# A change to a kernel

A Trainium2 kernel in raw Bass. Each change is traced through the code before it is run; then its result is given, and at the end why.

## The inputs

From the reference program:

~~~python
kernel_name = 'mk_prb_d2_jaxref_r8_e03c52'
~~~

The reference program's inputs, by name, type and shape:

~~~text
L0_attn_x: float32 [8, 512, 128]
L0_attn_W_q: float32 [128, 128]
L0_attn_W_dkv: float32 [128, 32]
L0_attn_W_uk: float32 [32, 128]
L0_attn_W_uv: float32 [32, 128]
L0_attn_W_o: float32 [128, 128]
L0_attn_ln_gamma: float32 [32]
L0_attn_ln_beta: float32 [32]
L0_ffn_Wg: float32 [128, 8]
L0_ffn_bg: float32 [8]
L0_ffn_W1: float32 [8, 128, 512]
L0_ffn_b1: float32 [8, 512]
L0_ffn_W2: float32 [8, 512, 128]
L0_ffn_b2: float32 [8, 128]
L1_attn_cons_vec: float32 [16]
L1_attn_Wq: float32 [128, 128]
L1_attn_bq: float32 [128]
L1_attn_Wk: float32 [128, 128]
L1_attn_bk: float32 [128]
L1_attn_Wv: float32 [128, 128]
L1_attn_bv: float32 [128]
L1_attn_cg_W: float32 [128, 16]
L1_attn_cg_b: float32 [16]
L1_attn_am_W: float32 [16, 16]
L1_attn_am_b: float32 [16]
L1_attn_ca_Win: float32 [128, 384]
L1_attn_ca_bin: float32 [384]
L1_attn_ca_Wout: float32 [128, 128]
L1_attn_ca_bout: float32 [128]
L1_attn_mc_Win: float32 [128, 384]
L1_attn_mc_bin: float32 [384]
L1_attn_mc_Wout: float32 [128, 128]
L1_attn_mc_bout: float32 [128]
L1_attn_Wo: float32 [128, 128]
L1_attn_bo: float32 [128]
L1_ffn_w1_w: float32 [512, 128]
L1_ffn_w1_s: float32 [512]
L1_ffn_w2_w: float32 [512, 128]
L1_ffn_w2_s: float32 [512]
L1_ffn_h1_w: float32 [512, 512]
L1_ffn_h1_s: float32 [512]
L1_ffn_h2_w: float32 [512, 512]
L1_ffn_h2_s: float32 [512]
L1_ffn_w3_w: float32 [128, 512]
L1_ffn_w3_s: float32 [128]
~~~

## The kernel

This version passes the check below. Parts that the changes do not touch are left out, as marked.

~~~python
from contextlib import ExitStack
from dataclasses import dataclass
import numpy as np
import concourse.bass as bass
from concourse import mybir
P = 128
F32 = mybir.dt.float32
I32, U32 = mybir.dt.int32, mybir.dt.uint32
F16 = mybir.dt.float16
BF16 = mybir.dt.bfloat16
ACT = mybir.ActivationFunctionType
ALU = mybir.AluOpType
AX = mybir.AxisListType
B, T, D = 8, 512, 128
NC = T // P
NH, HD = 16, 8
NG, GH = 4, 4
MH, MD = 4, 32
E, HC = 8, 4
LAT = 32
# ... lines 21 to 23 left out
WIDE = [("l0_q", 128), ("l0_qr", 128), ("l0_o", 128), ("l1_q", 128), ("l1_k", 128), ("l1_v", 128),
# ... lines 25 to 30 left out
CONST = [("ident", 128), ("mask", 128), ("tri", E * E), ("cos", T), ("sin", T), ("steps", 4), ("tile", 16)]
# ... lines 32 to 34 left out
    at, out = 0, {}
# ... lines 36 to 39 left out
def constants():
    ident = np.eye(P, dtype=np.float32)
# ... lines 42 to 44 left out
    tri = np.broadcast_to((e[None, :] < e[:, None]).astype(np.float32).reshape(1, E * E), (P, E * E))
# ... lines 46 to 51 left out
    steps = np.broadcast_to(128 * np.arange(4), (P, 4))
    tile = np.broadcast_to(np.arange(16), (P, 16))
    return np.ascontiguousarray(np.concatenate([ident, mask, tri, cos_rows, sin_rows, steps, tile], axis=1), dtype=np.float32)
S = 80
LAG = 15
LG = LAT + E
# ... lines 58 to 68 stand in the diff
    b: int
    gr: int
    start: int
    n: int
    main: int
# ... lines 74 to 81 stand in the diff
    for start, kind, b, gr in every:
        main = main_kind(kind)
        out.append(Group(kind, b, gr, start, len(out), mains if main else -1, -1 if main else mixes))
        mains, mixes = mains + main, mixes + (not main)
    return out
AT = {"l1_split": 14, "x_load": -59, "x_stat": -50, "x_root": -49, "x_norm": -48, "xT0": -39, "xT0_out": -38, "xr_hi": -43,
      "xr_lo": -42, "lat": -36, "lat_stat": -36, "lat_root": -34, "lat_norm": -33, "latT": -33, "latT_out": -32, "q0": -34,
      "q0_out": -33, "q0r": -32, "q0r_out": -31, "q0_sum": -30, "q0_send": -27, "k0": -19, "k0_out": -18, "k0r": -16,
      "k0r_out": -15, "k0_sum": -15, "k0_send": -12, "rank0": -35, "rank1": -32, "rank2": -33, "gex": -33, "gates": -29,
      "pos": -29, "starts": -27, "slots": -25, "addresses": -25, "pick": -10, "v0a": 3, "v0a_out": 4, "v0b": 30,
# ... lines 92 to 106 left out
AT.update({("up", i): at for i, at in enumerate((9, 12, 13, 16, 17, 20, 22, 24, 25, 29, 30, 32, 34, 35, 38), 0)})
AT.update({("down", i): at for i, at in enumerate((13, 15, 17, 19, 21, 23, 25, 27, 31, 32, 33, 35, 37, 39, 42), 0)})
AT.update({("wup", i): at for i, at in enumerate((5, 7, 7, 10, 12, 15, 17, 19, 21, 25, 25, 25, 29, 31, 33), 0)})
AT.update({("wdn", i): at for i, at in enumerate((9, 11, 13, 15, 17, 19, 21, 23, 25, 27, 29, 31, 33, 35, 37), 0)})
AT.update({("scatter", i): at for i, at in enumerate((-16, -15, -16, -15), 0)})
AT.update({("gather", i): at for i, at in enumerate((45, 46, 48, 49), 0)})
AT.update({("xg_load", i): at for i, at in enumerate((-5, -4, 7, 19), 0)})
AT.update({("xg", i): at for i, at in enumerate((7, 15, 23, 31), 0)})
AT.update({("xg_out", i): at for i, at in enumerate((7, 15, 23, 31), 0)})
AT.update({("y_out", i): at for i, at in enumerate((19, 28, 36, 42), 0)})
# ... lines 117 to 123 stand in the diff
AT.update({("load", i): at for i, at in enumerate((1, 14, 25), 4)})
AT.update({("fa", i): at for i, at in enumerate((133, 135, 137, 139), 0)})
AT.update({("silu", i): at for i, at in enumerate((134, 136, 138, 141), 0)})
AT.update({("fb", i): at for i, at in enumerate((134, 136, 138, 141), 0)})
AT.update({("glu", i): at for i, at in enumerate((135, 137, 139, 142), 0)})
AT.update({("glu_low", i): at for i, at in enumerate((136, 138, 140, 143), 0)})
AT.update({("g1", i): at for i, at in enumerate((142, 145, 147, 149), 0)})
AT.update({("hid1", i): at for i, at in enumerate((145, 147, 149, 151), 0)})
AT.update({("gelu1_hi", i): at for i, at in enumerate((152, 152, 152, 153), 0)})
AT.update({("gelu1_low", i): at for i, at in enumerate((153, 153, 153, 153), 0)})
# ... lines 134 to 137 left out
STAGE = {name: "front" for name in AT}
for name_ in AT:
    head = name_ if isinstance(name_, str) else name_[0]
    if head.split("_")[0] in ("x1", "xT1", "xl1", "cg", "mod", "q1", "k1", "caq", "cak") and not head.startswith("ca_"):
        STAGE[name_] = "prep"
    elif head.split("_")[0] in ("ca", "cav"):
        STAGE[name_] = "ca"
    elif head.split("_")[0] in ("v1", "bo"):
        STAGE[name_] = "mid"
    elif head in ("spread1", "h1", "h1_out"):
        STAGE[name_] = "last" if name_[1] == NG - 1 else "mid"
    elif head in ("back1", "ctx"):
        STAGE[name_] = "last"
    elif head.split("_")[0] in ("fa", "fb", "silu", "glu", "gelu1", "gelu2", "g1", "g2", "hid1", "hid2", "f3"):
# ... lines 152 to 160 stand in the diff
    elif head.startswith("rank") or head in ("gex", "gates", "pos", "starts", "slots", "addresses", "pick", "scatter") \
# ... lines 162 to 168 stand in the diff
    every = sorted([(first_time(name, b), i, name, b) for i, name in enumerate(names) for b in range(B)]
                   + [(at, i, name, b) for at, i, name, b in more], key=lambda e: e[:2])
    return {(name, b): n for n, (_, _, name, b) in enumerate(every)}
def batches(name):
    return (0,) if name[0] == "warm0" else (B - 1,) if name[0] == "warm1" else range(B)
DUE = {(time(name, b), name): b for name in AT for b in batches(name)}
def due(G, name):
    return DUE.get((G, name))
M_USES = (["v0a", "v0b", "wo0", "gT", "f3"] + [(f"h{L}", g) for g in range(NG) for L in range(2)]
          + ["back0", "back1", "cav", "ca_o", "mc_o", "mcq", "mck", "mcv", "wo1"])
# ... lines 179 to 187 left out
def build(nc, x_in, wide_in, lat_in, cols_in, rows_in, const_in, split_in, am_in, cons_in, b2_in, out):
    WIDE_AT, n_wide = places(WIDE)
# ... lines 190 to 193 left out
    L1_AT = WIDE_AT["l1_q"][0]
    n_l1 = WIDE_AT["ca_v"][1] - L1_AT
    GROUPS = groups_in_order()
    FIRST_G, LAST_G = time("x_load", 0) - 1, time("store", B - 1) + 1
    SETUP = time("xT0", 0) + 1
    UNIT = {g.start + j: (g, j) for g in GROUPS for j in range(8)}
    TRANS = {at + LAG: unit for at, unit in UNIT.items()}
    VALUE = {(g.n, c): g.start + 2 * c + LAG + 3 for g in GROUPS for c in range(NC)}
    VALUE_AT = {at: (GROUPS[n], c) for (n, c), at in VALUE.items()}
    COPY_AT = {VALUE[g.n, NC - 1] + 1: g for g in GROUPS}
    assert len(UNIT) == 8 * len(GROUPS)
    MAIN = {(g.kind, g.b, g.gr): g for g in GROUPS}
    MAINS = [g for g in GROUPS if g.main >= 0]
    MIXES = [g for g in GROUPS if g.mix >= 0]
    MBANK = numbered(M_USES, [(g.start + 10, 2.5, "mrow", g.n) for g in GROUPS])
    UBANK = numbered(U_USES)
    DENS = [(VALUE[g.n, NC - 1], 1.5, "den", g.n) for g in MIXES]
    NBANK = numbered(N_USES, DENS)
    BANK = {"m": MBANK, "u": UBANK, "n": NBANK}
    FULL = {"m": MBANK, "u": UBANK, "n": numbered([name for name in N_USES if name[0] != "y"], DENS)}
    QMAX, totals = {}, [0, 0]
    for g in GROUPS:
# ... lines 216 to 218 left out
    for at, name, w, b, n in sorted((time(at, b), name, w, b, n) for at, name, w, n in SPLITS for b in range(B)):
# ... lines 220 to 223 left out
    OLD, last = {}, {}
# ... lines 225 to 231 left out
    with ctx:
        def sb(name, shape, dt=F32):
            return ctx.enter_context(nc.sbuf_tensor(name, shape, dt))
        wide = sb("wide", [P, n_wide])
        pack = sb("pack", [P, T + 3 * 128])
        latT, latw = pack[0:LAT, 0:T], pack[0:LAT, T:T + 3 * 128]
        b2, gT = pack[32:64, 0:T], pack[32:64, T:T + P]
# ... lines 239 to 242 left out
        FIRST_F, _ = SPLIT_AT["F1"]
# ... lines 244 to 261 left out
        def V(name, i=0, n=P):
            a, _ = COLS_AT[name]
# ... lines 264 to 267 left out
        def C(name):
            a, b = CONST_AT[name]
            return const[:, a:b]
# ... lines 271 to 282 left out
        xr = sb("xr", [P, NC, 2, D], F16)
# ... lines 284 to 286 left out
        yg = sb("yg", [P, 2 * NC, D])
# ... lines 288 to 299 left out
        vp = sb("vp", [P, NC, NH, 32])
# ... lines 301 to 318 left out
        hh = sb("hh", [P, 2, T], F16)
        hl = sb("hl", [P, 2, T], F16)
        sel = sb("sel", [P, NC, E], F16)
        off = sb("off", [P, NC, E])
        prec = sb("prec", [P, P], F16)
        ones16 = sb("ones16", [P, P], F16)
# ... lines 325 to 341 stand in the diff
        wexp1 = nc.dram_tensor("wexp1", (E, P, 512 + HC), F32, kind="Internal").ap()
        wexp2 = nc.dram_tensor("wexp2", (E, P, 512), F32, kind="Internal").ap()
        xslots = nc.dram_tensor("xslots", (ROWS_X, 2 * D), F16, kind="Internal").ap()
        yslots = nc.dram_tensor("yslots", (ROWS_X, D), F32, kind="Internal").ap()
        relm = nc.dram_tensor("relm", (2, 2, 2, P, T), F16, kind="Internal").ap()
        psum = ctx.enter_context(nc.psum_tensor("banks", [P, 8, 512], F32))
        SCO, TRA, OUT, M, U, N = 0, 2, 4, 5, 6, 7
# ... lines 349 to 352 left out
        def sem(name):
            if name not in sems:
                sems[name] = ctx.enter_context(nc.semaphore(name))
            return sems[name]
        stage = probs[:, :, :, :].rearrange("p a g t -> p a (g t)")
# ... lines 358 to 392 left out
        def keys(g, c):
# ... lines 394 to 404 left out
        def full(engine, bank, name, b):
            engine.wait_ge(sem(f"{bank}_full"), FULL[bank][name, b] + 1)
        with nc.Block() as block:
            @block.tensor
            def _(pe):
# ... lines 410 to 416 left out
                def score(g, j):
                    c, pair = j // 2, j % 2
                    kw, _ = width(g, c)
                    if j == 0:
                        if main(g):
                            pe.wait_ge(sem(f"kq{g.gr}"), 32 * (g.main // NG + 1))
# ... lines 423 to 438 left out
                def trans(g, j):
                    c, pair = j // 2, j % 2
                    _, q0 = width(g, c)
                    if j == 0:
                        pe.wait_ge(sem(f"qmax{g.n % 2}"), QMAX[g.n])
                    for s in range(2):
                        h, tile = 2 * pair + s, 2 * (8 * g.n + j) + s
                        if tile >= 2:
                            pe.wait_ge(sem("exp"), tile - 1)
# ... lines 448 to 451 left out
                        mm(TRA + s, slice(q0, T), lhsT, rhs, True, True).then_inc(sem("trans"), 1)
                def value(g, c):
# ... lines 454 to 456 left out
                        pe.wait_ge(sem("exp"), GH * (NC * g.n + c + 1))
# ... lines 458 to 466 left out
                    _, q0 = width(g, c)
# ... lines 468 to 492 left out
                        last = nc.tensor.transpose(psum[:, bank, ch(c)], xn[:, c, :], C("ident"))
# ... lines 494 to 504 left out
                def opening(G):
# ... lines 506 to 509 left out
                    if (b := due(G, "lat")) is not None:
                        own("u", "lat", b)
                        taken(pe, "u", "xT0", b)
                        first, _ = WIDE_AT["dkv"]
# ... lines 514 to 536 left out
                def few_rows(G):
                    for k, name in enumerate(("k0", "k0r")):
                        if (b := due(G, name)) is not None:
                            taken(pe, "u", "latT", b)
                            own("n", name, b)
                            project(N, latw[:, 128 * k:128 * k + 128], latT[:, :]).then_inc(sem("n_full"), 1)
# ... lines 543 to 558 left out
                def few_cols(G):
                    if (u := UNIT.get(G - 10)) is not None and u[1] == 0:
                        max_rows(u[0])
                    if (b := due(G, "latT")) is not None:
                        own("u", "latT", b)
                        taken(pe, "u", "lat", b)
                        for c in range(NC):
                            last = nc.tensor.transpose(psum[0:LAT, U, ch(c)], latn[:, c, :], C("ident"))
                        last.then_inc(sem("u_full"), 1)
# ... lines 568 to 574 stand in the diff
                    own("n", "pos", b)
                    mm(N, slice(0, NC * E), prec[:, :], sel[:, :, :].rearrange("p c e -> p (c e)"), True, False)
                    for c in range(NC - 1):
                        mm(N, slice(E * (c + 1), NC * E), ones16[:, :], sel[:, c:c + 1, :].broadcast_to([P, NC - 1 - c, E]),
                           False, c == NC - 2)
                    for c in range(NC):
# ... lines 581 to 600 left out
                def down(b, t):
# ... lines 602 to 610 left out
                    last.then_inc(sem("down"), 1)
# ... lines 612 to 630 left out
                                    last = nc.tensor.transpose(psum[:, M, ch(c)], osb[:, g.main % 2, ch(c)], C("ident"))
# ... lines 632 to 640 left out
                def between(G):
                    if (b := due(G, "wo0")) is not None:
# ... lines 643 to 645 left out
                        pe.wait_ge(sem("scaled"), 2 * b + 2)
# ... lines 647 to 660 left out
                    if (b := due(G, "cav")) is not None:
                        own("m", "cav", b)
                        split_values(M, "ca_v").then_inc(sem("m_full"), 1)
# ... lines 664 to 685 left out
                def ffn(G, late):
# ... lines 687 to 706 left out
                def mixing(G):
                    for name in ("ca", "mc"):
                        if (b := due(G, f"{name}_o")) is not None:
                            pe.wait_ge(sem("oc"), OCS[f"{name}_mul", b] + 1)
                            own("m", f"{name}_o", b)
                            project(M, W(f"{name}_o"), oc[:, :]).then_inc(sem("m_full"), 1)
                    for name, w in (("mcq", "mc_q"), ("mck", "mc_k")):
                        if (b := due(G, name)) is not None:
                            taken(pe, "m", "back1", b)
                            own("m", name, b)
                            project(M, W(w), ctxT[:, b % 2, :]).then_inc(sem("m_full"), 1)
                    if (b := due(G, "mcv")) is not None:
                        own("m", "mcv", b)
                        values(M, ctxT[:, b % 2, :], W("mc_v")).then_inc(sem("m_full"), 1)
                    if (b := due(G, "wo1")) is not None:
                        pe.wait_ge(sem("ctx2"), b + 1)
                        own("m", "wo1", b)
                        values(M, ctxT[:, b % 2, :], W("l1_o")).then_inc(sem("m_full"), 1)
# ... lines 725 to 749 left out
            def _(dve):
                v = nc.vector
                count = [0]
                def link(ins):
                    count[0] += 1
                    ins.then_inc(sem("dve_chain"), 1)
                    dve.wait_ge(sem("dve_chain"), count[0])
                def reduce_unit(g, j):
                    c, pair = j // 2, j % 2
                    kw, _ = width(g, c)
# ... lines 760 to 771 left out
                def max_out(g):
# ... lines 773 to 775 left out
                    v.tensor_copy(mrow[:, g.n % 2, :], psum[0:GH * NC, M, 0:P]).then_inc(sem("m_taken"), 1)
                def norm_stats(src):
                    for c in range(NC):
                        ins = v.bn_stats(stats[:, c, :], src(c))
                    link(ins)
                    for c in range(NC):
                        ins = v.bn_aggr(mv[:, c, :], stats[:, c, :])
                    link(ins)
                    v.tensor_scalar(ve[:, :], mv[:, :, 1], EPS, None, ALU.add).then_inc(sem("ve"), 1)
                def normalise(b, tag):
                    dve.wait_ge(sem("rstd"), NORMS[f"{tag}_stat", b] + 1)
                    for c in range(NC):
                        ins = v.tensor_scalar(xn[:, c, :], xs[:, b % 4, c, :], mv[:, c, 0:1], rstd[:, c:c + 1],
                                              ALU.subtract, ALU.mult)
                    ins.then_inc(sem("xn"), 1)
                def turned(b, name, tmp, trig):
                    full(dve, "n", name, b)
                    v.tensor_tensor(out=tmp[:, :], in0=psum[:, N, :], in1=C(trig), op=ALU.mult).then_inc(sem("n_taken"), 1)
                def rank_parts(b, k):
# ... lines 795 to 803 stand in the diff
                        for c in range(NC):
                            ins = v.tensor_tensor(out=cmp2[:, c, :, :], in0=cmp2[:, c, :, :], in1=tri, op=ALU.mult)
# ... lines 806 to 813 stand in the diff
                            full(dve, "n", "pos", b - 1)
                        v.tensor_copy(sel[:, :, :], gates[:, :, :]).then_inc(sem("sel"), 1)
                        v.tensor_scalar(off[:, :, :], gates[:, :, :], -4096.0, 4096.0, ALU.mult, ALU.add)
                        link(v.tensor_reduce(gmax[:, :], lg[:, :, :], AX.X, ALU.max))
                        v.tensor_tensor(out=lg[:, :, :], in0=lg[:, :, :],
                                        in1=gmax[:, :].unsqueeze(2).broadcast_to([P, NC, E]),
                                        op=ALU.subtract).then_inc(sem("lg"), 1)
# ... lines 821 to 827 stand in the diff
                    link(v.tensor_reduce(till, cnt[:, :, :], AX.X, ALU.add))
                    link(v.tensor_tensor(out=cmp1[:, 0, :, :], in0=tri, in1=till.unsqueeze(1).broadcast_to([P, E, E]), op=ALU.mult))
                    link(v.tensor_reduce(begin[:, :], cmp1[:, 0, :, :], AX.X, ALU.add))
                def slots(b):
                    link(v.scalar_tensor_tensor(out=lead, in0=per_expert(begin[:, :]), scalar=float(P),
                                                in1=psum[:, N, 0:NC * E].rearrange("p (c e) -> p c e", e=E),
                                                op0=ALU.mult, op1=ALU.add))
                    link(v.tensor_tensor(out=till, in0=till, in1=begin[:, :], op=ALU.add))
                    v.tensor_tensor(out=first[:, 1, :, :], in0=lead, in1=off[:, :, :], op=ALU.subtract)
                    v.tensor_tensor(out=first[:, 0, :, :], in0=lead, in1=off[:, :, :], op=ALU.add)
                    v.tensor_tensor(out=late_f[:, :, :], in0=C("tile")[0:1, :].unsqueeze(2).broadcast_to([1, NT + 1, E - 1]),
                                    in1=till[0:1, 0:E - 1].unsqueeze(1).broadcast_to([1, NT + 1, E - 1]), op=ALU.is_ge) \
# ... lines 840 to 856 stand in the diff
                    link(ins)
# ... lines 858 to 868 stand in the diff
                    link(v.reciprocal(gsum[:, :], gsum[:, :]))
                    v.tensor_tensor(out=gates[:, :, :], in0=gates[:, :, :],
                                    in1=gsum[:, :].unsqueeze(2).broadcast_to([P, NC, E]), op=ALU.mult) \
                        .then_inc(sem("gates"), 1)
                def opening(G):
                    if (b := due(G, "x_stat")) is not None:
# ... lines 875 to 883 left out
                    if (b := due(G, "lat_norm")) is not None:
                        dve.wait_ge(sem("rstd"), NORMS["lat_stat", b] + 1)
                        for c in range(NC):
                            ins = v.tensor_scalar(latn[:, c, :], psum[:, U, LG * c:LG * c + LAT], mv[:, c, 0:1],
                                                  rstd[:, c:c + 1], ALU.subtract, ALU.mult)
                        ins.then_inc(sem("u_taken"), 1)
# ... lines 890 to 898 left out
                    if (b := due(G, "k0r_out")) is not None:
                        if b >= 2:
                            dve.wait_ge(sem("oc"), OCS["ca_mul", b - 2] + 1)
# ... lines 902 to 915 left out
                def experts(G):
                    for t in range(NT):
                        if (b := due(G - 1, ("up", t))) is not None:
                            n = NT * b + t
                            taken(dve, "u", ("up", t), b)
                            if n >= 2:
                                dve.wait_ge(sem("down"), n - 1)
                            v.tensor_copy(hh[:, n % 2, :], hm[:, n % 2, :]).then_inc(sem("hh"), 1)
# ... lines 924 to 934 left out
                def between(G):
                    if (b := due(G, "wo0_out")) is not None:
                        full(dve, "m", "wo0", b)
                        xf = xs[:, b % 4, :, :].rearrange("p c d -> p (c d)")
                        v.tensor_tensor(out=xf, in0=xf, in1=psum[:, M, :], op=ALU.add).then_inc(sem("m_taken"), 1)
# ... lines 940 to 944 left out
                    if (b := due(G, "q1_out")) is not None:
                        full(dve, "n", "q1", b)
                        dve.wait_ge(sem("mod"), b + 1)
                        sent, _ = SENT["q1", b]
                        if sent:
                            dve.wait_ge(sem("relay0"), sent)
                        v.scalar_tensor_tensor(out=w32[:, 0, :], in0=psum[:, N, :], scalar=V("bq"), in1=g_t[:, :],
                                               op0=ALU.add, op1=ALU.mult).then_inc(sem("n_taken"), 1)
# ... lines 953 to 957 left out
                    if (b := due(G, "v1_out")) is not None:
                        full(dve, "u", "v1", b)
                        for c in range(NC):
                            ins = v.tensor_tensor(out=vp[:, c, :, 0:HD],
                                                  in0=psum[:, U, ch(c)].rearrange("p (h d) -> p h d", d=HD),
                                                  in1=R("bv").rearrange("p (h d) -> p h d", d=HD), op=ALU.add)
                        ins.then_inc(sem("u_taken"), 1)
                def ffn_first(G):
                    for o in range(HC):
                        if (b := due(G, ("silu", o))) is not None:
                            dve.wait_ge(sem("tanh"), HC * b + o + 1)
                            v.scalar_tensor_tensor(out=g_t[:, :], in0=g_t[:, :], scalar=1.0, in1=psum[:, U, :],
                                                   op0=ALU.add, op1=ALU.mult).then_inc(sem("u_taken"), 1)
# ... lines 971 to 980 left out
                def ffn(G):
# ... lines 982 to 992 left out
                def mixing(G):
                    for kind in ("ca", "mc"):
                        for k in range(NC):
                            if (b := due(G - k, f"{kind}_div")) is not None:
# ... lines 997 to 1001 left out
                                ins = v.reciprocal(r_b[:, ch(k)], psum[:, N, ch(k)])
                                if k == NC - 1:
                                    ins.then_inc(sem("n_taken"), 1)
                                elif direct(g):
                                    ins.then_inc(sem("quarter"), 1)
                    if (b := due(G, "ctx")) is not None:
                        full(dve, "m", "back1", b)
                        taken(dve, "m", "ca_o", b)
                        v.scalar_tensor_tensor(out=ctxT[:, b % 2, :], in0=psum[:, M, :], scalar=1.0 - CAUSAL_W, in1=mixa[:, :],
                                               op0=ALU.mult, op1=ALU.add).then_inc(sem("m_taken"), 1)
# ... lines 1012 to 1016 left out
                    if (b := due(G, "ctx2")) is not None:
                        taken(dve, "m", "mc_o", b)
                        v.scalar_tensor_tensor(out=ctxT[:, b % 2, :], in0=ctxT[:, b % 2, :], scalar=1.0 - META_W, in1=r_b[:, :],
                                               op0=ALU.mult, op1=ALU.add).then_inc(sem("ctx2"), 1)
                    if (b := due(G, "wo1_out")) is not None:
# ... lines 1022 to 1024 left out
                        v.tensor_tensor(out=xf, in0=xf, in1=psum[:, M, :], op=ALU.add).then_inc(sem("m_taken"), 1)
                def set_up():
                    dve.wait_ge(sem("s_in"), 6 * 16)
                    dve.wait_ge(sem("s_const"), 16)
                    nc.vector.tensor_copy(ident16[:, :], C("ident"))
# ... lines 1030 to 1037 left out
                    nc.vector.tensor_tensor(out=r_a[:, 0:1], in0=V("cg_b"), in1=V("am_b"), op=ALU.add).then_inc(sem("s_set"), 1)
                    dve.wait_ge(sem("s_set"), 1)
                    dve.wait_ge(sem("s_am"), 1)
                    nc.vector.tensor_tensor(out=r_b[:, 0:1], in0=psum[:, 0, 0:1], in1=r_a[:, 0:1], op=ALU.add).then_inc(sem("s_set"), 1)
# ... lines 1042 to 1071 left out
            def _(act):
                a = nc.scalar
                def exp_unit(g, j):
                    c, pair = j // 2, j % 2
                    _, q0 = width(g, c)
# ... lines 1077 to 1079 left out
                    if old is not None:
                        before, k = old
                        if pair == 0:
                            act.wait_ge(sem("pv"), NC * before.n + k + 1)
                        if not main(before):
                            if k in (1, 2):
                                if not direct(before):
                                    act.wait_ge(sem("psums"), 4 * before.mix + 2 * k - 1 + pair)
                            elif pair == 0:
                                full(act, "n", "den", before.n)
                    for s in range(2):
                        act.wait_ge(sem("trans"), 2 * (8 * g.n + j) + s + 1)
                        a.activation(keys(g, c)[:, 2 * pair + s, q0:T], psum[:, TRA + s, q0:T],
                                     ACT.Exp, scale=SCALE[main(g)]).then_inc(sem("exp"), 1)
                def out_copy(g):
                    if main(g):
# ... lines 1096 to 1099 left out
                        a.activation(osb[:, g.main % 2, :], psum[:, OUT, :], ACT.Copy).then_inc(sem("out_taken"), 1)
                    else:
                        act.wait_ge(sem("pv"), NC * (g.n + 1))
                        a.activation(oc[:, :], psum[:, OUT, :], ACT.Copy).then_inc(sem("out_taken"), 1)
                def take_projection(b, name, bank, B_, w, bias):
                    full(act, bank, name, b)
                    sent, _ = SENT[name, b]
# ... lines 1107 to 1110 left out
                def opening(G):
                    if (b := due(G, "xT0_out")) is not None:
                        full(act, "u", "xT0", b)
                        a.activation(xT[:, :], psum[:, U, :], ACT.Copy).then_inc(sem("u_taken"), 1)
# ... lines 1115 to 1121 left out
                    if (b := due(G, "v0a_out")) is not None:
                        full(act, "m", "v0a", b)
                        for c in range(NC):
                            ins = a.activation(vp[:, c, 0:12, 0:HD], psum[:, M, P * c:P * c + 96].rearrange("p (h d) -> p h d", d=HD),
                                               ACT.Copy)
                        ins.then_inc(sem("m_taken"), 1)
                    if (b := due(G, "v0b_out")) is not None:
                        full(act, "m", "v0b", b)
                        for c in range(NC):
                            ins = a.activation(vp[:, c, 12:16, 0:HD], psum[:, M, 32 * c:32 * c + 32].rearrange("p (h d) -> p h d", d=HD),
                                               ACT.Copy)
                        ins.then_inc(sem("m_taken"), 1)
                def experts(G):
                    if (b := due(G, "xr_hi")) is not None:
# ... lines 1136 to 1138 left out
                        a.activation(xr[:, :, 0, :], xn[:, :, :], ACT.Copy).then_inc(sem("xr_hi"), 1)
# ... lines 1140 to 1148 left out
                    for t in range(NT):
                        if (b := due(G, ("up", t))) is not None:
                            n = NT * b + t
                            full(act, "u", ("up", t), b)
                            if n >= 2:
                                act.wait_ge(sem("h_lo"), n - 1)
                            bias = wt1[:, n % 3, 512:]
                            for hc in range(HC):
                                ins = a.activation(hm[:, n % 2, ch(hc)], psum[:, U, ch(hc)], ACT.Relu, bias=bias[:, hc:hc + 1])
                            ins.then_inc(sem("u_taken"), 1)
                    for k in range(2):
                        if (b := due(G, ("scale", k))) is not None:
# ... lines 1161 to 1167 stand in the diff
                            act.wait_ge(sem("down"), NT * b + 4 * q + tiles(q))
                            if b or q:
                                act.wait_ge(sem("y_in"), 16 * (NC * b + q))
                            a.activation(yv[:, 0:P * tiles(q)], psum[:, N, 0:P * tiles(q)], ACT.Copy).then_inc(sem("n_taken"), 1)
                def between(G):
                    if (b := due(G, "gT_out")) is not None:
                        full(act, "m", "gT", b)
                        a.activation(gT[:, :], psum[0:NC * E, M, 0:P], ACT.Copy).then_inc(sem("m_taken"), 1)
                    if (b := due(G, "back0_out")) is not None:
                        full(act, "m", "back0", b)
                        a.activation(oT[:, :], psum[:, M, :], ACT.Copy).then_inc(sem("m_taken"), 1)
                    if (b := due(G, "xT1_out")) is not None:
# ... lines 1180 to 1183 left out
                        a.activation(xh[:, :], psum[:, N, :], ACT.Copy).then_inc(sem("n_taken"), 1)
                    if (b := due(G, "cg_out")) is not None:
                        full(act, "n", "cg", b)
                        a.activation(g_t[:, :], psum[:, N, :], ACT.Tanh, scale=0.5, bias=mod_bias[:, :]).then_inc(sem("n_taken"), 1)
# ... lines 1188 to 1190 left out
                def ffn(G):
                    for o in range(HC):
                        if (b := due(G, ("fa", o))) is not None:
                            full(act, "u", ("fa", o), b)
                            a.activation(g_t[:, :], psum[:, U, :], ACT.Tanh, scale=half_s1[:, o:o + 1]).then_inc(sem("tanh"), 1)
                        if (b := due(G, ("glu", o))) is not None:
                            taken(act, "u", ("fb", o), b)
                            a.activation(h_hi[:, 0, o, :], h32[:, o, :], ACT.Copy).then_inc(sem("g_hi"), 1)
# ... lines 1199 to 1220 left out
                for G in range(FIRST_G, LAST_G):
# ... lines 1222 to 1224 left out
                    if G == time("l1_split", 0):
                        a.activation(l1_hi[:, :], wide[:, L1_AT:L1_AT + n_l1], ACT.Copy).then_inc(sem("l1_hi"), 1)
# ... lines 1227 to 1236 left out
                    for n, (at, w) in enumerate(LOADS):
                        if G == time(("split", n), 0):
                            act.wait_ge(sem(f"staged{n}"), 16)
                            a.activation(half(n, 0), staged(n), ACT.Copy).then_inc(sem("w_hi"), 1)
            @block.gpsimd
            def _(pool):
                zero = pool.to_reg(0.0)
                p_ = nc.gpsimd
                count = [0]
                def link(ins):
                    count[0] += 1
                    ins.then_inc(sem("pool_chain"), 1)
                    pool.wait_ge(sem("pool_chain"), count[0])
                def causal(g, c):
                    pool.wait_ge(sem("exp"), GH * (NC * g.n + c + 1))
# ... lines 1252 to 1257 left out
                def experts(G):
                    if (b := due(G, "xr_lo")) is not None:
                        pool.wait_ge(sem("xr_hi"), b + 1)
                        p_.tensor_tensor(out=xr[:, :, 1, :], in0=xn[:, :, :], in1=xr[:, :, 0, :], op=ALU.subtract).then_inc(sem("xr_lo"), 1)
                    for c in range(NC):
                        if (b := due(G, ("scatter", c))) is not None:
                            if c == 0:
                                pool.wait_ge(sem("xr_lo"), b + 1)
                                pool.wait_ge(sem("idx"), b + 1)
                                if b:
                                    pool.wait_ge(sem("xg0"), 32 * b)
                                    pool.wait_ge(sem("xg1"), 32 * b)
# ... lines 1270 to 1276 stand in the diff
                            n = NT * b + t
                            pool.wait_ge(sem("hh"), n + 1)
                            p_.tensor_tensor(out=hl[:, n % 2, :], in0=hm[:, n % 2, :], in1=hh[:, n % 2, :],
                                             op=ALU.subtract).then_inc(sem("h_lo"), 1)
                    for c in range(NC):
                        if (b := due(G, ("gather", c))) is not None:
                            if c == 0:
                                pool.wait_ge(sem("y_in"), 16 * NC * (b + 1))
                                if b:
# ... lines 1286 to 1292 stand in the diff
                    pool.wait_ge(sem("exp"), 2 * (8 * g.n + j) + 2)
                    if c == 1 and pair == 0:
                        pool.wait_ge(sem("pv"), NC * g.n + 1)
                    if c > 1:
                        pool.wait_ge(sem("psums"), 4 * g.mix + pair + 1)
                    p_.tensor_tensor(out=psums[:, hs, :], in0=psums[:, hs, :], in1=probs[:, c % 2, hs, :],
                                     op=ALU.add).then_inc(sem("psums"), 1)
                def norms(G):
                    for tag in ("x", "lat", "x1"):
                        if (b := due(G, f"{tag}_root")) is not None:
                            pool.wait_ge(sem("ve"), NORMS[f"{tag}_stat", b] + 1)
                            p_.tensor_tensor(out=rstd[:, :], in0=ve[:, :], in1=neghalf[:, :], op=ALU.pow).then_inc(sem("rstd"), 1)
                def splits(G):
                    if (b := due(G, "xl1")) is not None:
                        taken(pool, "n", "xT1", b)
                        p_.tensor_tensor(out=xl[:, :], in0=xT1, in1=xh[:, :], op=ALU.subtract).then_inc(sem("xl"), 1)
                    for name, w in (("q0", 0), ("k0", 1)):
                        if (b := due(G, f"{name}_sum")) is not None:
                            taken(pool, "n", f"{name}r", b)
                            sent, _ = SENT[name, b]
                            if sent:
                                pool.wait_ge(sem(f"relay{w}"), sent)
                            p_.tensor_tensor(out=w32[:, w, :], in0=r_a[:, :], in1=r_b[:, :], op=ALU.add).then_inc(sem("rope"), 1)
# ... lines 1316 to 1318 left out
                    if (b := due(G, "mod")) is not None:
                        taken(pool, "n", "cg", b)
                        p_.tensor_scalar(g_t[:, :], g_t[:, :], 0.5, 0.5, ALU.mult, ALU.add).then_inc(sem("mod"), 1)
# ... lines 1322 to 1329 left out
                def ffn(G):
# ... lines 1331 to 1336 left out
                    if (b := due(G, "bo")) is not None:
                        pool.wait_ge(sem("xn"), XNS["x1_norm", b] + 1)
                        p_.tensor_tensor(out=xs[:, b % 4, :, :], in0=xs[:, b % 4, :, :],
                                         in1=R("bo").unsqueeze(1).broadcast_to([P, NC, D]), op=ALU.add).then_inc(sem("x_bo"), 1)
                    if (b := due(G, "f3_add")) is not None:
# ... lines 1342 to 1344 left out
                        p_.tensor_tensor(out=xf, in0=xf, in1=r_a[:, :], op=ALU.add).then_inc(sem("x_ffn"), 1)
                def mixing(G):
                    for kind in ("ca", "mc"):
                        if (b := due(G, f"{kind}_mul")) is not None:
# ... lines 1349 to 1356 left out
                            p_.tensor_tensor(out=oc[:, left], in0=oc[:, left], in1=r_b[:, left], op=ALU.mult).then_inc(sem("oc"), 1)
                p_.memset(pack[:, 0:T], 0.0).then_inc(sem("s_zero"), 1)
                p_.memset(kp[:, :, :], 0.0).then_inc(sem("s_zero"), 1)
                p_.memset(vp[:, :, :, :], 0.0).then_inc(sem("s_zero"), 1)
                pool.wait_ge(sem("s_zero"), 3)
                p_.memset(vp[:, :, :, HD:HD + 1], 1.0).then_inc(sem("s_zero"), 1)
# ... lines 1363 to 1380 left out
            def _(sp):
# ... lines 1382 to 1389 left out
                def send_q(b, L, name):
                    sp.wait_ge(sem("low0"), LOWS[name, b])
                    if b:
                        for gr in range(NG):
                            sp.wait_ge(sem(f"kq{gr}"), 32 * (MAIN[f"a{L}", b - 1, 0].main // NG + 1))
# ... lines 1395 to 1400 left out
                def spread(b, L, gr):
# ... lines 1402 to 1404 left out
                    if g.main >= NG:
                        sp.wait_ge(sem("trans"), 16 * (MAINS[g.main - NG].n + 1))
                    sp.dma_start(qs[:, gr, :], relq[L, 32 * gr:32 * gr + 32, :, :].rearrange("r j t -> (r j) t")).then_inc(sem(f"kq{gr}"), 16)
                    sp.dma_start(kp[:, gr, :], relk[L, 32 * gr:32 * gr + 32, :, :].rearrange("d j t -> (d j) t")).then_inc(sem(f"kq{gr}"), 16)
                def send_mix(b, kind, k, name):
                    sp.wait_ge(sem(f"low{k}"), LOWS[name, b])
                    if b:
                        sp.wait_ge(sem("qkc"), 96 * (MAIN[kind, b - 1, 0].mix + 1))
# ... lines 1413 to 1438 left out
                def load_up(b, t):
                    n = NT * b + t
                    if t == 0:
                        sp.wait_ge(sem("owner"), b + 1)
                    if n == 0:
                        sp.wait_ge(sem("w_kept"), STORED_W)
# ... lines 1445 to 1457 stand in the diff
                    if b or q >= 2:
                        was, last = (b, q - 2) if q >= 2 else (b - 1, q + 2)
                        full(sp, "u", ("xg", last), was)
                    sp.dma_start(xg[:, q % 2, 0:tiles(q), :], slot_rows(xslots, q)).then_inc(sem(f"xg{q % 2}"), 16)
                def store_slots(b, q):
                    taken(sp, "n", ("y", q), b)
                    if b:
                        sp.wait_ge(sem("gath"), 128 * b)
# ... lines 1466 to 1488 left out
                sp.dma_start(blank[:, 0:NG * T], zeros).then_inc(sem("planes"), 16)
                sp.dma_start(blank[:, NG * T:], zeros[:, 0:2 * D * NT - NG * T]).then_inc(sem("planes"), 16)
                b1_at, _ = COLS_AT["b1"]
# ... lines 1492 to 1533 left out
                sp.wait_ge(sem("stored"), 16 * B)
def kernel(**inputs):
# ... lines 1536 to 1543 left out
    ca, mc = a["L1_attn_ca_Win"], a["L1_attn_mc_Win"]
    cab, mcb = a["L1_attn_ca_bin"], a["L1_attn_mc_bin"]
    wide = _np.concatenate([
# ... lines 1547 to 1565 left out
    split = _np.concatenate([
# ... lines 1567 to 1580 left out
~~~

## The check

Each version is built for the chip and then run in the instruction-level simulator with its race detector on. The run must end, and the outputs must be finite and agree with the reference within bounds. A version can fail by a data race, a semaphore race, a deadlock, NaN or inf, wrong values, a read of memory that it has not written, or a refusal by the build. The simulator fills memory that was never written with NaN and refuses most reads of bytes that still belong to an earlier tile.

## Change 1, to the kernel above

~~~diff
--- before.py
+++ after.py
@@ -58,11 +58,14 @@
 TURNS = (6, 3, 3)
 NT = 15
 ROWS_X = NT * 128
-PLAN = [("a0", "front", 8 * gr, gr) for gr in range(NG)] + [("ca", "ca", 112, 0)]
+PLAN = [("a0", "early", 8 * gr, gr) for gr in range(NG)] + [("ca", "ca", 112, 0)]
 PLAN += [("a1", "mid", at, gr) for gr, at in enumerate((120, 128, 136))] + [("a1", "last", 152, NG - 1), ("mc", "tail", 224, 0)]
 A1_AT = (120, 128, 136, 152)
-MOVE = {"route": {0: 6}, "warm0": {-1: -6}, "warm1": {-1: 6}, "front": {}, "keys": {0: -8, 1: -5}, "joined": {0: 3}, "prep": {0: 13},
-        "ca": {-1: -24}, "mid": {-1: -24}, "last": {-1: -30}, "ffn": {-1: -24}, "tail": {-2: -12, -1: -52}}
+MOVE = {"route": {0: 30, 1: -19}, "warm0": {0: 30}, "warm1": {-1: 6}, "front": {0: 24, 1: -26}, "early": {0: 24, 1: -24},
+        "keys": {0: 16, 1: -34}, "joined": {0: 27}, "prep": {0: 30, 1: 3}, "ca": {0: 8, -1: -24}, "mid": {0: 8, -1: -24}, "last": {-1: -30},
+        "ffn": {0: 4, -1: -24}, "tail": {-2: -12, -1: -52}, ("spread0", 2): {0: -8}, ("spread0", 3): {0: -19}, "v0a": {0: -18, 1: 9},
+        "v0b": {0: -43}, "v0a_out": {0: -18, 1: 9}, "v0b_out": {0: -42}, "xr_hi": {1: 10}, "xr_lo": {1: 10}, ("h0", 0): {1: -1},
+        ("h0_out", 0): {1: -1}, "xl1": {0: -2}, "ca_mul": {0: -1}, "k0r": {2: 4}, "k0r_out": {2: 4}, "k0_sum": {2: 4}, "k0_send": {2: 4}}
 @dataclass
 class Group:
     kind: str
@@ -74,8 +77,10 @@
     mix: int
 def main_kind(kind):
     return kind in ("a0", "a1")
+def own_move(name, b):
+    return MOVE[name].get(b, MOVE[name].get(b - B, 0)) if name in MOVE else 0
 def moved(stage, b):
-    return S * b + MOVE[stage].get(b, MOVE[stage].get(b - B, 0))
+    return S * b + own_move(stage, b)
 def groups_in_order():
     every = sorted((at + moved(stage, b), kind, b, gr) for kind, stage, at, gr in PLAN for b in range(B))
     out, mains, mixes = [], 0, 0
@@ -117,7 +122,7 @@
 AT.update({("y_store", i): at for i, at in enumerate((20, 29, 37, 43), 0)})
 AT.update({("w_store", i): at for i, at in enumerate((-4, -3, -2, 2), 0)})
 AT.update({("turn", i): at for i, at in enumerate((72, 6, 47), 0)})
-AT.update({("warm0", i): at for i, at in enumerate((34, 37, 43, 47, 51, 55, 56, 57, 66, 68), 0)})
+AT.update({("warm0", i): at for i, at in enumerate((66, 70, 76), 0)})
 AT.update({("warm1", i): at for i, at in enumerate((178, 181, 186, 188, 192, 192, 194, 194, 197, 199), 0)})
 AT.update({("scale", i): at for i, at in enumerate((52, 51), 0)})
 AT.update({("split", i): at for i, at in enumerate((-12, -11, -2, 3, 7, 21, 35), 0)})
@@ -152,9 +157,11 @@
         STAGE[name_] = "ffn"
     elif head.split("_")[0] in ("mcq", "mck", "mcv", "mc", "ctx2", "wo1", "store"):
         STAGE[name_] = "tail"
+    elif head.split("_")[0] in ("x", "xT0", "xr", "lat", "latT", "q0", "q0r", "v0a", "v0b") or head in ("h0", "h0_out", "spread0"):
+        STAGE[name_] = "early"
     elif head.split("_")[0] in ("k0", "k0r"):
         STAGE[name_] = "keys"
-    elif head in ("scale", "back0", "back0_out", "wo0", "wo0_out") or name_ in (("h0", NG - 1), ("h0_out", NG - 1)):
+    elif head in ("scale", "back0", "back0_out", "wo0", "wo0_out"):
         STAGE[name_] = "joined"
     elif head in ("warm0", "warm1"):
         STAGE[name_] = head
@@ -162,7 +169,7 @@
             or name_ in (("xg_load", 0), ("xg_load", 1)):
         STAGE[name_] = "route"
 def time(name, b):
-    return AT[name] + moved(STAGE[name], b)
+    return AT[name] + moved(STAGE[name], b) + own_move(name, b)
 def first_time(name, b):
     return time(("down", 4 * name[1]), b) if name[0] == "y" else time(name, b)
 def numbered(names, more=()):
@@ -325,17 +332,21 @@
         cnt = sb("cnt", [P, E, NC])
         begin = sb("begin", [P, E])
         late_f = sb("late_f", [1, NT + 1, E - 1])
-        owner = sb("owner", [1, NT + 1], I32)
+        owner = sb("owner", [1, 2, NT + 1], I32)
         first = sb("first", [P, 2, NC, E])
         best = sb("best", [P, 2, NC])
-        idx = sb("idx", [P, 2 * NC], U32)
-        gk = sb("gk", [P, 2, NC])
+        idx = sb("idx", [P, 2, 2 * NC], U32)
+        gk = sb("gk", [P, 2, 2, NC])
         lg = sb("lg", [P, NC, E])
         gex = sb("gex", [P, NC, E])
         gmax = sb("gmax", [P, NC])
         gsum = sb("gsum", [P, NC])
-        gates = sb("gates", [P, NC, E])
-        cmp1, cmp2 = (hh[:, k, :].bitcast(F32).rearrange("p (c e f) -> p c e f", e=E, f=E) for k in range(2))
+        gates2 = sb("gates2", [P, 2, NC, E])
+        cmp2 = sb("cmp2", [P, NC, E, E])
+        dead, _ = WIDE_AT["ca_q"]
+        def compared(b):
+            at = wide[:, dead:dead + NC * E * E] if b else hh[:, 0, :].bitcast(F32)
+            return at.rearrange("p (c e f) -> p c e f", e=E, f=E)
         am, cons = r_a[0:16, 128:256], r_a[0:16, 256:257]
         relq = nc.dram_tensor("relq", (2, P, 4, T), F16, kind="Internal").ap()
         relk = nc.dram_tensor("relk", (2, P, 4, T), F16, kind="Internal").ap()
@@ -568,7 +579,7 @@
                     if (b := due(G, "gT")) is not None:
                         pe.wait_ge(sem("gates"), b + 1)
                         own("m", "gT", b)
-                        nc.tensor.transpose(psum[0:NC * E, M, 0:P], gates[:, :, :].rearrange("p c e -> p (c e)"), C("ident")) \
+                        nc.tensor.transpose(psum[0:NC * E, M, 0:P], gates2[:, b % 2, :, :].rearrange("p c e -> p (c e)"), C("ident")) \
                             .then_inc(sem("m_full"), 1)
                 def positions(b):
                     pe.wait_ge(sem("sel"), b + 1)
@@ -795,9 +806,8 @@
                     mine = lg[:, :, :].unsqueeze(3).broadcast_to([P, NC, E, E])
                     other = lg[:, :, :].unsqueeze(2).broadcast_to([P, NC, E, E])
                     tri = C("tri").rearrange("p (e f) -> p e f", f=E)
+                    cmp1, gates = compared(b), gates2[:, b % 2, :, :]
                     if k == 0:
-                        if b:
-                            dve.wait_ge(sem("down"), NT * b)
                         v.tensor_tensor(out=cmp1[:, :, :, :], in0=other, in1=mine, op=ALU.is_gt)
                         link(v.tensor_tensor(out=cmp2[:, :, :, :], in0=other, in1=mine, op=ALU.is_equal))
                     if k == 1:
@@ -806,8 +816,8 @@
                         link(ins)
                         link(v.tensor_tensor(out=cmp1[:, :, :, :], in0=cmp1[:, :, :, :], in1=cmp2[:, :, :, :], op=ALU.add))
                     if k == 2:
-                        if b:
-                            full(dve, "m", "gT", b - 1)
+                        if b >= 2:
+                            full(dve, "m", "gT", b - 2)
                         link(v.tensor_reduce(gates[:, :, :], cmp1[:, :, :, :], AX.X, ALU.add))
                         link(v.tensor_scalar(gates[:, :, :], gates[:, :, :], 1.5, None, ALU.is_lt))
                         if b:
@@ -821,7 +831,7 @@
                 def per_expert(t):
                     return t.unsqueeze(1).broadcast_to([P, NC, E])
                 def expert_starts(b):
-                    tri = C("tri").rearrange("p (e f) -> p e f", f=E)
+                    tri, cmp1 = C("tri").rearrange("p (e f) -> p e f", f=E), compared(b)
                     full(dve, "n", "pos", b)
                     link(v.tensor_tensor(out=cnt[:, :, :], in0=psum[:, N, NC * E:NC * E + E].unsqueeze(2).broadcast_to([P, E, NC]),
                                          in1=C("steps").unsqueeze(1).broadcast_to([P, E, NC]), op=ALU.is_gt))
@@ -840,17 +850,18 @@
                         .then_inc(sem("n_taken"), 1)
                     taken(dve, "n", "pos", b)
                 def addresses(b):
-                    if b:
-                        dve.wait_ge(sem("gath"), 128 * b)
-                    v.tensor_reduce(idx[:, 0:NC], first[:, 0, :, :], AX.X, ALU.min)
-                    v.tensor_reduce(idx[:, NC:2 * NC], first[:, 1, :, :], AX.X, ALU.max).then_inc(sem("idx"), 1)
+                    if b >= 2:
+                        dve.wait_ge(sem("gath"), 128 * (b - 1))
+                    v.tensor_reduce(idx[:, b % 2, 0:NC], first[:, 0, :, :], AX.X, ALU.min)
+                    v.tensor_reduce(idx[:, b % 2, NC:2 * NC], first[:, 1, :, :], AX.X, ALU.max).then_inc(sem("idx"), 1)
                     v.tensor_reduce(best[:, 0, :], first[:, 0, :, :], AX.X, ALU.min)
                     link(v.tensor_reduce(best[:, 1, :], first[:, 1, :, :], AX.X, ALU.max))
-                    if b:
-                        dve.wait_ge(sem("down"), NT * b)
+                    if b >= 2:
+                        dve.wait_ge(sem("down"), NT * (b - 1))
                     with nc.allow_low_precision("counts up to seven"):
-                        v.tensor_reduce(owner[:, :], late_f[:, :, :], AX.X, ALU.add).then_inc(sem("owner"), 1)
+                        v.tensor_reduce(owner[:, b % 2, :], late_f[:, :, :], AX.X, ALU.add).then_inc(sem("owner"), 1)
                 def pick(b):
+                    gates = gates2[:, b % 2, :, :]
                     for k in range(2):
                         ins = v.tensor_tensor(out=first[:, k, :, :], in0=first[:, k, :, :],
                                               in1=best[:, k, :].unsqueeze(2).broadcast_to([P, NC, E]), op=ALU.is_equal)
@@ -858,11 +869,12 @@
                     for k in range(2):
                         ins = v.tensor_tensor(out=first[:, k, :, :], in0=first[:, k, :, :], in1=gates[:, :, :], op=ALU.mult)
                     link(ins)
-                    if b:
-                        dve.wait_ge(sem("scaled"), 2 * b)
-                    v.tensor_reduce(gk[:, :, :], first[:, :, :, :], AX.X, ALU.add).then_inc(sem("gk"), 1)
+                    if b >= 2:
+                        dve.wait_ge(sem("scaled"), 2 * (b - 1))
+                    v.tensor_reduce(gk[:, b % 2, :, :], first[:, :, :, :], AX.X, ALU.add).then_inc(sem("gk"), 1)
                     dve.wait_ge(sem("gk"), b + 1)
                 def gate_weights(b):
+                    gates = gates2[:, b % 2, :, :]
                     dve.wait_ge(sem("gex"), b + 1)
                     link(v.tensor_tensor(out=gates[:, :, :], in0=gates[:, :, :], in1=gex[:, :, :], op=ALU.mult))
                     link(v.tensor_reduce(gsum[:, :], gates[:, :, :], AX.X, ALU.add))
@@ -1161,7 +1173,7 @@
                             act.wait_ge(sem("gath"), 128 * (b + 1))
                             act.wait_ge(sem("gk"), b + 1)
                             for c in range(NC):
-                                ins = a.activation(yg[:, NC * k + c, :], yg[:, NC * k + c, :], ACT.Copy, scale=gk[:, k, c:c + 1])
+                                ins = a.activation(yg[:, NC * k + c, :], yg[:, NC * k + c, :], ACT.Copy, scale=gk[:, b % 2, k, c:c + 1])
                             ins.then_inc(sem("scaled"), 1)
                     for q in range(NC):
                         if (b := due(G, ("y_out", q))) is not None:
@@ -1270,7 +1282,7 @@
                                 else:
                                     pool.wait_ge(sem("planes"), 96)
                             for k in range(2):
-                                p_.indirect_dma_start(xslots, bass.IndirectOffsetOnAxis(idx[:, NC * k + c:NC * k + c + 1], 0),
+                                p_.indirect_dma_start(xslots, bass.IndirectOffsetOnAxis(idx[:, b % 2, NC * k + c:NC * k + c + 1], 0),
                                                       xr[:, c, :, :].rearrange("p a d -> p (a d)"), None).then_inc(sem("scat"), 16)
                     for t in range(NT):
                         if (b := due(G - 1, ("up", t))) is not None:
@@ -1286,7 +1298,7 @@
                                     full(pool, "m", "wo0", b - 1)
                             for k in range(2):
                                 p_.indirect_dma_start(yg[:, NC * k + c, :], None, yslots,
-                                                      bass.IndirectOffsetOnAxis(idx[:, NC * k + c:NC * k + c + 1], 0)).then_inc(sem("gath"), 16)
+                                                      bass.IndirectOffsetOnAxis(idx[:, b % 2, NC * k + c:NC * k + c + 1], 0)).then_inc(sem("gath"), 16)
                 def sum_keys(g, j):
                     c, pair = j // 2, j % 2
                     hs = slice(2 * pair, 2 * pair + 2)
@@ -1445,13 +1457,13 @@
                     if n >= 3:
                         full(sp, "u", ("up", (n - 3) % NT), (n - 3) // NT)
                         taken(sp, "u", ("up", (n - 3) % NT), (n - 3) // NT)
-                    e = sp.value_load(owner[0:1, t:t + 1], min_val=0, max_val=E - 1)
+                    e = sp.value_load(owner[0:1, b % 2, t:t + 1], min_val=0, max_val=E - 1)
                     sp.dma_start(wt1[:, n % 3, :], wexp1[bass.ds(e, 1), :, :].rearrange("e p f -> (e p) f")).then_inc(sem(f"wup{n % 3}"), 16)
                 def load_down(b, t):
                     n = NT * b + t
                     if n >= 3:
                         sp.wait_ge(sem("down"), n - 2)
-                    e = sp.value_load(owner[0:1, t:t + 1], min_val=0, max_val=E - 1)
+                    e = sp.value_load(owner[0:1, b % 2, t:t + 1], min_val=0, max_val=E - 1)
                     sp.dma_start(wt2[:, n % 3, :], wexp2[bass.ds(e, 1), :, :].rearrange("e p f -> (e p) f")).then_inc(sem(f"wdn{n % 3}"), 16)
                 def load_slots(b, q):
                     sp.wait_ge(sem("scat"), 128 * (b + 1))
~~~

### Trace

1. Hunks in order.
- PLAN/MOVE: the a0 groups become stage "early". Per-batch shifts are rewritten for nearly all stages, and single names get shifts too.
- own_move/moved/time: a name's own shift is added to its stage's.
- warm0: three entries instead of ten.
- STAGE: x, xT0, xr, lat, q0, v0, h0 and spread0 go to "early"; h0/h0_out for group 3 leave "joined".
- Buffers: owner, idx, gk and gates2 get two slots by b % 2. cmp2 gets its own tensor. cmp1 becomes `compared(b)`: hh slot 0 for b = 0, 256 columns of `wide` from ca_q for b ≥ 1.
- gT, rank_parts, expert_starts, addresses, pick, gate_weights, scale, scatter, gather, load_up and load_down: indexing by slot. Waits on down, gT, gath and scaled are relaxed by one batch, and rank_parts loses its wait on `down`.

2. The shift arithmetic. `own_move(name, b)` looks up b, then b - B, else 0. For "route", b = 0 gives 30, b = 1 gives 80 - 19 = 61, b = 2 gives 160. For "front", b = 0 gives 24 and b = 1 gives 54. For "early", b = 0 gives 24 and b = 1 gives 56. String names that also have an own entry (v0a, xr_hi, k0r, xl1, ca_mul) are not stage names, so no shift counts twice. The warm names are tuples, and `("warm0", i)` is not a MOVE key. This arithmetic is sound.

3. Doubled idx. Writer for batch b: `if b >= 2: dve.wait_ge(sem("gath"), 128 * (b - 1))`. Each batch adds 4 × 2 × 16 = 128. At b = 2, slot 0 was last read by batch 0's gathers, complete at 128, and 128 * 1 = 128. At b = 7, slot 1 was read by batch 5, the sixth, complete at 768 = 128 * 6. The batch's scatters precede its gathers on the data path through xslots and yslots. The b - 2 protection holds, and the readers index `idx[:, b % 2, ...]`.

4. Doubled owner, gk and gates2. owner at b = 2 waits for down ≥ 15, all tiles of batch 0. SP loads the owner value into a register before it issues the weight DMA that each down needs, so batch 0's reads are over. gk at b = 2 waits for scaled ≥ 2, two increments per batch. gates2 at b = 2 waits for `full(dve, "m", "gT", b - 2)`, the PE transpose that reads the slot. The sel and off readers of gates belong to the same batch on DVE. Slot reuse is covered in each.

5. Operand shapes. `first` reduces [P,2,NC,E] into `gk[:, b % 2, :, :]` = [P,2,NC]; `late_f` [1,16,7] into `owner[:, b % 2, :]` = [1,16]; the index column is [P,1]. cmp1 has 4 × 8 × 8 = 256 fp32 elements: hh slot 0 holds 512 fp16, bitcast to 256, and the wide slice has 256 columns. All agree.

6. cmp1 in hh for b = 0, with the `down` wait gone. Batch 0's hh uses begin at ("up", 0) = 9 + 24 = 33, copied by DVE at 34. starts of batch 0 is at -27 + 30 = 3. Writer and reader are both DVE, with a link after each cmp1 write that is read later. PE cannot read hh before sem hh. For b ≥ 1 hh is no longer touched, which is why the wait could go. cmp2 is private to DVE. This part closes.

7. cmp1 in wide for b ≥ 1: are the ca_q columns dead by then? The printed consumer of that region is ACT:
`if G == time("l1_split", 0): a.activation(l1_hi[:, :], wide[:, L1_AT:L1_AT + n_l1], ACT.Copy)`
with `L1_AT = WIDE_AT["l1_q"][0]` and `n_l1 = WIDE_AT["ca_v"][1] - L1_AT`. The range runs from l1_q to the end of ca_v. WIDE's later order is in lines left out; a ca_q between l1_v and ca_v fits both the range and the name `dead`, which supposes a copy taken earlier.

8. The times. `AT["l1_split"]` is 14. Its head "l1" matches no printed STAGE branch, so it stays "front": 14 + 24 = 38 for b = 0. rank0 of batch 1 is on "route": -35 + 61 = 26; rank1 is 29, rank2 28; starts is -27 + 61 = 34. The first writes into wide come at G = 26 and the last at G = 34, before the split at G = 38. Under the former MOVE, l1_split stood at 14 and rank0 of batch 1 at 80 - 35 = 45. The order has inverted.

9. Does a wait hold DVE back? The printed rank_parts at k = 0 has none left: `v.tensor_tensor(out=cmp1[:, :, :, :], in0=other, in1=mine, op=ALU.is_gt)` follows directly. Its call site is left out, but a wait there on l1_hi would have DVE at step 26 wait for ACT step 38. ACT itself has gex of batch 1 at -33 + 61 = 28, which must follow `lg` from rank_parts, so such a wait would be a cycle. No workable order puts the split first.

10. What the split then sees. Columns ca_q onward hold is_gt results plus tie counts and, in the first 64, `tri * till` products: finite small numbers, not weights. l1_hi copies these for ca_q and probably ca_k. The low part is made from wide after l1_hi; its lines are left out, but the original weights are gone by then. The ca attention feeds ctx and the output of every batch.

11. Race or only wrong values? The rank0 write precedes sem lg, which the exponential of batch 1 must take (its lines are left out, and on this core it belongs on ACT). ACT's program reaches G = 28 before 38, so that write is ordered before the split's read. For the rank1 write at 29 and the starts write at 34: ACT's ("up", 2) at 13 + 24 = 37 has n = 2 and waits h_lo ≥ 1; Pool's first h_lo waits hh ≥ 1, which DVE increments at its step 34. If starts stands before that copy within step 34, the chain orders it as well. The position of the call is left out, so an unordered pair remains possible there.

12. Other places. The probs staging and the a0 groups both shift by 24 for batch 0, so their distance is unchanged. Shifted bank users are renumbered by `numbered` from the same times. Bank order for the moved k0r and v0 names rests on lines left out, so it stays open. SBUF grows by about 1.4 KiB per partition, and no total can be formed.

13. Weighing. The certain fault is that batch 1's ranking overwrites ca_q in wide (G = 26 to 34) before l1_split reads it (G = 38). Most accesses are ordered by lg or by the hh chain, so the likeliest first failure is finite outputs far from the reference. A race report on the starts write is the second possibility. The residual doubt is that left-out lines place ca_q elsewhere or change l1_split's time. Forecast: wrong values.

Verdict before the run: it gives wrong values (chance of passing: 10 in 100).

### Result

The version failed with a data race.

~~~text
RaceCondition: Single-core race (core 0)
WRITE(vp) without proper synchronization with prior op READ(vp) which is PE instruction #1727, but this WRITE is only synchronized with PE instructions through #1726.
Prior Instruction I-2605 :  PE Matmult wait:S[exp]>=184 out=[dt.float32@banks_set+2048:[[4096, 32], [1, 512]]] in=[dt.float32@probs_set+2048:[[4096, 128], [1, 512]], dt.float32@vp_set+768:[[2048, 128], [1, 32]]] start_tensor_calc=False stop_tensor_calc=False tile_size=(128, 32) tile_position=(0, 0) 
Current Instruction I-21107 : ACT Activation out=[dt.float32@vp_set+512:[[2048, 128], [32, 12], [1, 8]]] in=[dt.float32@banks_set+2688:[[4096, 128], [1, 96]], 0, 1, 0] func=ActivationFunctionType.Copy 
~~~

## Trying a fix

The write is `v0a_out`: `vp_set+512` is chunk 1, heads 0 to 11, and `banks_set+2688` is bank M, column 128. The read starts at head 8 of chunk 1; its wait, 184 = 4 * (4 * 11 + 2), gives `value` of group 11, c = 1. Group 11 is a1, batch 0, gr 2. `"mid": {0: 8, ...}` starts it at 144, so its values run at 162, 164, 166 and 168. Batch 2's `v0a` and `v0a_out` stayed at 163 and 164, formerly after values ending at 160. `v0a` must follow 168 in PE order. An ACT wait at 164 would deadlock on later exponentials, so both names move by 8. Steps 7 to 10 of the trace give another too-early overwrite: batch 1's `compared` in `wide`. Its free place is `hh` slot 1.

~~~diff
--- before.py
+++ after.py
@@ -64,6 +64,6 @@
 MOVE = {"route": {0: 30, 1: -19}, "warm0": {0: 30}, "warm1": {-1: 6}, "front": {0: 24, 1: -26}, "early": {0: 24, 1: -24},
         "keys": {0: 16, 1: -34}, "joined": {0: 27}, "prep": {0: 30, 1: 3}, "ca": {0: 8, -1: -24}, "mid": {0: 8, -1: -24}, "last": {-1: -30},
-        "ffn": {0: 4, -1: -24}, "tail": {-2: -12, -1: -52}, ("spread0", 2): {0: -8}, ("spread0", 3): {0: -19}, "v0a": {0: -18, 1: 9},
-        "v0b": {0: -43}, "v0a_out": {0: -18, 1: 9}, "v0b_out": {0: -42}, "xr_hi": {1: 10}, "xr_lo": {1: 10}, ("h0", 0): {1: -1},
+        "ffn": {0: 4, -1: -24}, "tail": {-2: -12, -1: -52}, ("spread0", 2): {0: -8}, ("spread0", 3): {0: -19}, "v0a": {0: -18, 1: 9, 2: 8},
+        "v0b": {0: -43}, "v0a_out": {0: -18, 1: 9, 2: 8}, "v0b_out": {0: -42}, "xr_hi": {1: 10}, "xr_lo": {1: 10}, ("h0", 0): {1: -1},
         ("h0_out", 0): {1: -1}, "xl1": {0: -2}, "ca_mul": {0: -1}, "k0r": {2: 4}, "k0r_out": {2: 4}, "k0_sum": {2: 4}, "k0_send": {2: 4}}
 @dataclass
@@ -346,5 +346,5 @@
         dead, _ = WIDE_AT["ca_q"]
         def compared(b):
-            at = wide[:, dead:dead + NC * E * E] if b else hh[:, 0, :].bitcast(F32)
+            at = wide[:, dead:dead + NC * E * E] if b >= 2 else hh[:, b, :].bitcast(F32)
             return at.rearrange("p (c e f) -> p c e f", e=E, f=E)
         am, cons = r_a[0:16, 128:256], r_a[0:16, 256:257]
~~~

Batch 2's `v0a` runs at 171, after the value at 168, and `v0a_out` at 172, before group 13 first reads `vp` at 178. Bank M is renumbered from the same times; a left-out user near 171 could still form a cycle. Batch 1's ranking uses `hh` slot 1 from 26 to 34, before DVE fills it at 37, and no space is added. Other shifted names may hide a further fault, so a pass is somewhat likelier than not. Chance of passing: 60 in 100.

The patched version deadlocked.

~~~text
DeadlockException: Deadlock detected!
simulate(): machine quiescent with 49 timeline(s) still parked — deadlock:
  core 0 I-15835: parked on SemWait { wait: SyncWait { sync_type: semaphore, id: 102, ant_name: Some("u_full"), wait_mode: sem_ge_imm, wait_value: Some(65), wait_reg: None }, receive_overhead_ns: 7 }
  core 0 I-15837: parked on DeviceAcquire { device: Engine { engine: DVE, component: WAIT_STAGE }, role: OTHER, parts: DeviceParts { mask: 65535, mode: 0 } }
  core 0 I-21135: parked on SemWait { wait: SyncWait { sync_type: semaphore, id: 102, ant_name: Some("u_full"), wait_mode: sem_ge_imm, wait_value: Some(66), wait_reg: None }, receive_overhead_ns: 4 }
  core 0 I-25451: parked on SemWait { wait: SyncWait { sync_type: semaphore, id: 159, ant_name: Some("hh"), wait_mode: sem_ge_imm, wait_value: Some(31), wait_reg: None }, receive_overhead_ns: 35 }
[cut]
~~~

### A second try, on top of the first

No race on `vp` is reported, and a deadlock that the first fault probably hid now shows. The cut message names semaphores, not engines. `hh` 31 is `n + 1` for n = 30, batch 2's `("up", 0)`, at 169. So the wait for `u_full` 66 is likely that of the same up unit. In bank U each user needs the previous one taken. The one before that up unit is likely batch 0's last unprinted ffn product. `"ffn": {0: 4, ...}` moved that and its taker 4 steps later, while batch 2's `xg` stayed at 167. PE at that up unit would then wait for that taker, and the taker for PE's later matmuls. Moving `xg` and `xg_out` to 170, `up` to 171 and the load behind `xg` to 170 restores room.

~~~diff
--- before.py
+++ after.py
@@ -66,5 +66,6 @@
         "ffn": {0: 4, -1: -24}, "tail": {-2: -12, -1: -52}, ("spread0", 2): {0: -8}, ("spread0", 3): {0: -19}, "v0a": {0: -18, 1: 9, 2: 8},
         "v0b": {0: -43}, "v0a_out": {0: -18, 1: 9, 2: 8}, "v0b_out": {0: -42}, "xr_hi": {1: 10}, "xr_lo": {1: 10}, ("h0", 0): {1: -1},
-        ("h0_out", 0): {1: -1}, "xl1": {0: -2}, "ca_mul": {0: -1}, "k0r": {2: 4}, "k0r_out": {2: 4}, "k0_sum": {2: 4}, "k0_send": {2: 4}}
+        ("h0_out", 0): {1: -1}, "xl1": {0: -2}, "ca_mul": {0: -1}, "k0r": {2: 4}, "k0r_out": {2: 4}, "k0_sum": {2: 4}, "k0_send": {2: 4},
+        ("xg", 0): {2: 3}, ("xg_out", 0): {2: 3}, ("xg_load", 2): {2: 3}, ("up", 0): {2: 2}}
 @dataclass
 class Group:
~~~

Batch 2 then runs `xg` at 170, `up` 0 at 171 and `up` 1 at 172, so their order in bank U is kept, and the `hh` copy at 172 still precedes `down` 0 at 173. The ffn times are left out, so three steps may be too few, or the blocked engine may be waiting for something else. Later batches have not been simulated either, and a further fault may be hidden. Failure is more likely than a pass. Chance of passing: 30 in 100.

The patched version passed the check.

The pass confirms that the race is gone and that the new times clear the deadlock; it was not run on a chip. Batch 2's first `xg` and `up` start later; a smaller shift in `"ffn": {0: 4, ...}` is another place to try. "names semaphores, not engines" is false: I-15837 shows `engine: DVE`. The bank U cycle and the harm in `wide` are guesses at left-out lines; no run tested the `hh` line alone.

## Why change 1 failed

The message itself gives the first rule: the overwrite of `vp` must be synchronized with the read. The printed wait in `v0a_out` is `full(act, "m", "v0a", b)`, which covers PE work only up to that `v0a`. Before the change the schedule alone protected these lines, because `v0a` was issued after the last value matmul of the old contents.

The second rule belongs to the deadlock. Where an engine waits for a bank to be freed, and the engine that frees it waits for a later instruction of that same engine, neither can go on. That this happened in bank U, with PE waiting at batch 2's `("up", 0)`, is likely, since later times for batch 2's first slot tile let the run end.

A chip is harmed by the first fault too: by the Trainium skill's page "PSUM — Partial Sum Buffer" an increment attached to an engine instruction fires when that instruction completes, and matmuls complete in program order. The increment of `v0a` therefore says nothing of a later value matmul, and layer 1 could read batch 2's values.

The trace in hindsight. Step 12 stopped short. Its "both shift by 24 for batch 0" holds for the stages `front` and `early`, but it never set the `a1` groups against the next writer of `vp`, and it left "the moved k0r and v0 names" open as a matter of bank order. PLAN, MOVE, `VALUE`, `v0a_out` and its printed wait were enough to find the race. Nor did the step set `ffn` of batch 0, moved by 4, against batch 2's `xg`, which did not move. Its "about 1.4 KiB" is also off: the printed shapes of cmp2, gates2, idx, gk and owner add 1,280 bytes per partition, which is 1.25 KiB.

Steps 7 to 11 followed an overwrite of `ca_q` before `l1_split`. Step 7 took ca_q to lie between l1_v and ca_v, and step 10 took its weights to be still needed in `wide` at the split; the printed lines show neither, so the "certain fault" of step 13 was not certain. No run reported it, and the patched version moved batch 1's ranking away, so its pass does not show that harm either. Steps 2 to 5 recount correctly, but step 2 stopped after route, front and early and never applied `mid` to batch 0.

To carry over. When a schedule table moves one stage, recompute for each shared buffer the last read of the old contents and the next overwrite, across batches. For each shared bank, also check that no engine waits for the next user before it has freed the bank from the previous one.
